# A change to a kernel

A Trainium2 kernel in raw Bass. Each change is traced through the code before it is run; then its result is given, and at the end why.

## The inputs

From the reference program:

~~~python
kernel_name = 'mk_seq_preln_d1_jaxref_r8_da3bb0'
~~~

The reference program's inputs, by name, type and shape:

~~~text
L0_attn_x: float32 [8, 512, 128]
L0_attn_Wq: float32 [128, 128]
L0_attn_bq: float32 [128]
L0_attn_Wk: float32 [128, 128]
L0_attn_bk: float32 [128]
L0_attn_Wv: float32 [128, 128]
L0_attn_bv: float32 [128]
L0_attn_Wo: float32 [128, 128]
L0_attn_bo: float32 [128]
L0_ffn_Wg_s: float32 [256, 128]
L0_ffn_Wu_s: float32 [256, 128]
L0_ffn_Wd_s: float32 [128, 256]
L0_ffn_Wg: float32 [8, 256, 128]
L0_ffn_Wu: float32 [8, 256, 128]
L0_ffn_Wd: float32 [8, 128, 256]
L0_ffn_Wr: float32 [8, 128]
L0_ffn_rb: float32 [8]
~~~

## The kernel

This version passes the check below. Parts that the changes do not touch are left out, as marked.

~~~python
from contextlib import ExitStack
import numpy as np
import concourse.bass as bass
from concourse import mybir
ALU = mybir.AluOpType
ACT = mybir.ActivationFunctionType
AX = mybir.AxisListType
F32 = mybir.dt.float32
F16 = mybir.dt.float16
U32 = mybir.dt.uint32
I32 = mybir.dt.int32
P = 128
ROWS, SEQ, DM = 8, 512, 128
HEADS, DK = 16, 8
GROUPS, PER = 4, 4
TT = SEQ // P
EXP, HID, CH = 9, 256, 2
ROUTED = EXP - 1
PAD = ROUTED + 6
EPS = 1e-5
GRID = 128.0
MAGIC_K, MAGIC_Q = 1.5 * 2.0 ** 15, 2.0 ** 15
KSCALE = 8.0
QSCALE = (GRID / KSCALE) * 30.0 / (np.sqrt(DK) * 2.0 * np.pi)
SIN_SCALE = -float(np.nextafter(np.float32(2.0 * np.pi / GRID), np.float32(0.0)))
PAIRS = HEADS // 2
SUM_ROW, BACK_ROW = 24, 25
def two_halves(hi, lo):
    bits = np.array([lo, hi], np.float16).view(np.float32)
    return float(bits[0])
TWO_MAGIC_Q = two_halves(MAGIC_Q, MAGIC_Q)
TWO_MAGIC_K = two_halves(MAGIC_K, MAGIC_K)
TWO_BACK_K = -two_halves(-MAGIC_K, -MAGIC_K)
XSCALE, WSCALE = 256.0, 64.0
HSCALE = 16.0
UNSCALE = 1.0 / (XSCALE * WSCALE)
DOWN_UNSCALE = 1.0 / (HSCALE * WSCALE)
WCOLS = 2 * HID + CH * DM
PIECES = WCOLS // P
GU_PIECES, D_PIECES = range(2 * CH), range(2 * CH, PIECES)
TO_WHOLE = 1.5 * 2.0 ** 23
SLOTS = 2 * GROUPS * TT
UNITS = SLOTS // 2
RING = 4
LAG = 4
LAST_SUMS = {0: 14, 2: 15}
TAIL = ROWS * SLOTS
TAIL_SUMS = {0: 14, 1: 15}
S_XT1, S_COPYX1, S_Q, S_SCALEQ, S_K, S_SCALEK, S_V = 1, 2, 3, 4, 8, 9, 11
S_QHI, S_QLO, S_KHI, S_KLO, S_PLACEV, S_KNEG = 5, 6, 10, 12, 13, 13
S_STOREQ, S_LOADQ, S_STOREK, S_LOADK = 7, 12, 14, 20
S_STATS1, S_AGGR1, S_POW1, S_APPLY1, S_ADDBO = 27, 28, 28, 29, 31
S_COPYO, S_OUT, S_RES, S_STATS2, S_AGGR2, S_POW2, S_APPLY2, S_XHI, S_XLO = 3, 6, 7, 8, 9, 9, 11, 14, 15
S_XT2, S_COPYX2, S_ROUTE, S_LOGIT, S_TANH, S_TOP, S_CHOOSE = 16, 17, 19, 20, 20, 21, 22
S_PREFIX, S_DISPATCH, S_SCATTER = 23, 24, 27
E_COPYO, E_OUT, E_RES, E_POW2, E_APPLY2, E_XHI, E_XLO = 1, 4, 5, 6, 8, 11, 13
E_XT2, E_COPYX2, E_ROUTE, E_LOGIT, E_TANH, E_TOP, E_CHOOSE = 16, 17, 20, 21, 21, 23, 25
E_TILES = 26
PLACE_AT = {1: 2, 3: 3, 9: 4, 11: 5, 17: 6, 19: 7}
FIRST_SHIFT = 2
DVE_COPIES = (0, 1, 2)
PREP_FIRST, PREP_EVERY = 12, 4
ROUTE_GROUPS = [(0, 1), (2, 3), (4, 5), (6,)]
DENSE = 7
GROUP_OF = {j: g for g, rows in enumerate(ROUTE_GROUPS) for j in rows}
GTILES = [2 * TT * len(rows) + ROUTED - 1 for rows in ROUTE_GROUPS]
MAXT = max(GTILES)
MAXN = TT * max(len(rows) for rows in ROUTE_GROUPS)
XT, GR, HR, HB, YR = 3, 2, 2, 4, 4
BATCH = 23
SETS = 3
def token_tile(g, j, t):
    return MAXN - TT * len(ROUTE_GROUPS[g]) + TT * ROUTE_GROUPS[g].index(j) + t
def scatter_slot(g, k):
    return SLOTS * (ROUTE_GROUPS[g][-1] + 1) + S_SCATTER + k + k // 2
SCATTERS = [2 * TT * len(rows) for rows in ROUTE_GROUPS]
SHARED, SPARSE, FULL = "shared", "sparse", "full"
def plan():
    shared = [(SLOTS * (j + 1) + S_COPYX2 + 3, (SHARED, j, t, None, 1)) for j in range(ROWS - 1) for t in range(TT)]
    sparse = [(scatter_slot(g, SCATTERS[g]) + 8, (SPARSE, g, i, None, 1)) for g in range(len(ROUTE_GROUPS)) for i in range(GTILES[g])]
    jobs, slots = [], []
    for a in range(SLOTS + 1, TAIL, 2):
        queue = sparse if sparse and sparse[0][0] <= a else shared
        if queue and queue[0][0] <= a:
            jobs.append(queue.pop(0)[1])
            slots.append(a)
    def in_twos(queue):
        out = []
        while queue:
            ready, (kind, row, t, e, _) = queue.pop(0)
            two = t % 2 == 0 and bool(queue) and queue[0][1][:3] == (kind, row, t + 1)
            if two:
                queue.pop(0)
            out.append((ready, (kind, row, t, e, 2 if two else 1)))
        return out
    sparse, late = in_twos(sparse), [job for _, job in in_twos(shared)]
    dense = [(SHARED, DENSE, t, None, 2) for t in range(0, TT, 2)] + [(FULL, DENSE, t, e, 2) for t in range(0, TT, 2) for e in range(ROUTED)]
    a = TAIL
    while sparse or late or dense:
        if sparse and sparse[0][0] <= a:
            jobs.append(sparse.pop(0)[1])
        elif late:
            jobs.append(late.pop(0))
        elif a >= TAIL + E_TILES and dense:
            jobs.append(dense.pop(0))
        else:
            a += 2
            continue
        slots.append(a)
        a += 2
    return jobs, slots
JOBS, GU_SLOT = plan()
NJ = len(JOBS)
GU_MAIN = sum(a < TAIL for a in GU_SLOT)
def down_slots():
    out = []
    for d, a in enumerate(GU_SLOT):
        if d < GU_MAIN and a + 6 >= TAIL:
            a = TAIL if a + 6 <= TAIL + 1 else out[-1] + 2
        else:
            a = a + 6
        out.append(max(a, out[-1]) if out else a)
    return out
D_SLOT = down_slots()
def down_homes():
    out = ["up"] * (GU_MAIN - 1) + ["gate"]
    for a in D_SLOT[GU_MAIN:]:
        out.append("r" if a >= TAIL + E_CHOOSE + 4 and out[-1] == "o" else "o")
    return out
D_HOME = down_homes()
ROUTED_JOBS = [d for d, job in enumerate(JOBS) if job[0] == SPARSE]
RANK = {d: r for r, d in enumerate(ROUTED_JOBS)}
LAST_JOB = {}
for _d, _job in enumerate(JOBS):
    LAST_JOB[_job[:2]] = _d
END = D_SLOT[-1] + 1
def batches():
    return [(g, a, min(a + BATCH, GTILES[g])) for g in range(len(ROUTE_GROUPS)) for a in range(0, GTILES[g], BATCH)]
BATCHES = batches()
LOADS = [(g, k, min(2, GTILES[g] - k)) for g in range(len(ROUTE_GROUPS)) for k in range(0, GTILES[g], 2)]
def load_of(d):
    _, g, t, _, _ = JOBS[d]
    return LOADS.index((g, t - t % 2, min(2, GTILES[g] - t + t % 2)))
LAST_OF_LOAD = {load_of(d): d for d in ROUTED_JOBS}
def row_slots():
    out = []
    for n, (g, _, _) in enumerate(LOADS):
        a = scatter_slot(g, SCATTERS[g]) + 1
        if n >= XT:
            a = max(a, GU_SLOT[LAST_OF_LOAD[n - XT]] + 1)
        out.append(max(a, out[-1]) if out else a)
    return out
ROW_SLOT = row_slots()
Y_SLOT = [D_SLOT[d] + 1 for d in ROUTED_JOBS]
LAST_RANK = [RANK[LAST_JOB[SPARSE, g]] for g in range(len(ROUTE_GROUPS))]
def gather_slots():
    taken = {scatter_slot(g, k) for g in range(len(ROUTE_GROUPS)) for k in range(SCATTERS[g])}
    out = []
    for g in range(len(ROUTE_GROUPS)):
        a, mine = Y_SLOT[LAST_RANK[g]] + 6, []
        while len(mine) < SCATTERS[g]:
            near = [a + d in taken for d in (-2, -1, 0, 1, 2)]
            if not (near[2] or near[0] and near[1] or near[1] and near[3] or near[3] and near[4]):
                mine.append(a)
                taken.add(a)
            a += 1
        out.append(mine)
    return out
GATHER_SLOT = gather_slots()
GATHERS_BEFORE = [sum(SCATTERS[:g]) for g in range(len(ROUTE_GROUPS))]
def combine_slot(g, row):
    last = GATHER_SLOT[g][2 * TT * (row + 1) - 1]
    if g == len(ROUTE_GROUPS) - 1:
        return last + 6
    return max(last + 8, TAIL + 16) if last + 8 >= TAIL else last + 8
END = max(END, combine_slot(len(ROUTE_GROUPS) - 1, 0) + TT + 3)
HI_ACT = [d for d in range(NJ) if d >= GU_MAIN]
_gathering = {a for slots in GATHER_SLOT for a in slots}
LO_DVE = [d for d in HI_ACT if GU_SLOT[d] + 2 in _gathering or GATHER_SLOT[-1][-1] <= GU_SLOT[d] <= GATHER_SLOT[-1][-1] + 3]
HI_DVE = [d for d in range(NJ) if d not in HI_ACT]
LO_POOL = [d for d in range(NJ) if d not in LO_DVE]
Y_ACT = [d for d in ROUTED_JOBS if D_SLOT[d] >= TAIL]
READ_DVE = [d for d in range(NJ) if d not in Y_ACT]
def at(slots):
    found = {}
    for i, a in enumerate(slots):
        found.setdefault(a, []).append(i)
    return found
GU_AT, D_AT = at(GU_SLOT), at(D_SLOT)
ROWS_AT, Y_AT = at(ROW_SLOT), at(Y_SLOT)
def first_use(g, first):
    return next(a for a, job in zip(GU_SLOT, JOBS) if job[:2] == (SPARSE, g) and job[2] + job[4] > first)
BATCH_AT = at([first_use(g, first) - 2 for g, first, _ in BATCHES])
TURNED = 6
for _j in range(ROWS - TURNED):
    assert GU_SLOT[LAST_JOB[SHARED, _j]] < SLOTS * (_j + TURNED + 1) + S_XT2
def scatters_at(a):
    return [(g, k // (2 * TT), k // 2 % TT, k % 2) for g in range(len(ROUTE_GROUPS))
            for k in range(SCATTERS[g]) if scatter_slot(g, k) == a]
def gathers_at(a):
    return [(g, k // (2 * TT), k // 2 % TT, k % 2) for g in range(len(ROUTE_GROUPS))
            for k, slot in enumerate(GATHER_SLOT[g]) if slot == a]
def combines_at(a):
    return [(g, row) for g, rows in enumerate(ROUTE_GROUPS) for row in range(len(rows)) if combine_slot(g, row) == a]
def combined_rows(g, row):
    return sum(len(rows) for rows in ROUTE_GROUPS[:g]) + row + 1
def prep_at(a):
    e, off = divmod(a - PREP_FIRST, PREP_EVERY)
    return e if 0 <= e < EXP and off == 0 else None
def sine_attention_moe_kernel(nc, x, wq, bq, wk, bk, wv, bv, wo, bo, wgu, wd, wr, rb, ident, out):
    with ExitStack() as ctx:
        def sb(name, shape, dt=F32):
            return ctx.enter_context(nc.sbuf_tensor(name, shape, dt))
        def ps(name, shape):
            return ctx.enter_context(nc.psum_tensor(name, shape, F32))
        def sem(name):
            return ctx.enter_context(nc.semaphore(name))
        def sems(name, n):
            return [sem(f"{name}{i}") for i in range(n)]
        def dram(name, shape, dt):
            return nc.dram_tensor(name, shape, dt, kind="Internal").ap()
        score = [ps(f"score{i}", [P, 2, SEQ]) for i in range(2)]
        tile_ps = ps("tile_ps", [P, 2, SEQ])
        o_ps, r_ps = (ps(n, [P, SEQ]) for n in ("o_ps", "r_ps"))
        sets = [tile_ps, score[0], score[1]]
        g_ps, d_ps = tile_ps[:, 0, :], tile_ps[:, 1, :]
        x_all = sb("x_all", [P, ROWS * TT * DM])
        keys = [sb(f"keys{i}", [P, PAIRS, SEQ], F16) for i in range(2)]
        queries = [sb(f"queries{i}", [P, PAIRS, SEQ], F16) for i in range(2)]
        magic, magic_sum, magic_back, two_back = (sb(n, [P, 1]) for n in ("magic", "magic_sum", "magic_back", "two_back"))
        vals = [sb(f"vals{i}", [P, TT, HEADS * 32]) for i in range(2)]
        attn = [sb(f"attn{i}", [P, PER, SEQ]) for i in range(RING)]
        wq_s, wk_s, wv_s, wo_s, id_s = (sb(n, [P, DM]) for n in ("wq_s", "wk_s", "wv_s", "wo_s", "id_s"))
        id16, upper, ones = (sb(n, [P, P], F16) for n in ("id16", "upper", "ones"))
        bv_s, bo_s = sb("bv_s", [P, DM]), sb("bo_s", [P, DM])
        bq_s, bk_s, bqs, bks = (sb(n, [P, 1]) for n in ("bq_s", "bk_s", "bqs", "bks"))
        wr_s, wr64, rb_s = sb("wr_s", [P, ROUTED]), sb("wr64", [P, ROUTED]), sb("rb_s", [P, ROUTED])
        wr_hi, wr_lo = sb("wr_hi", [P, ROUTED], F16), sb("wr_lo", [P, ROUTED], F16)
        stats = [sb(f"stats{i}", [P, TT, 6]) for i in range(2)]
        mv = [sb(f"mv{i}", [P, TT, 2]) for i in range(2)]
        var_eps = [sb(f"var_eps{i}", [P, TT]) for i in range(2)]
        rstd = [sb(f"rstd{i}", [P, TT]) for i in range(2)]
        minus_half = sb("minus_half", [P, TT])
        xn, xs = sb("xn", [P, TT, DM]), sb("xs", [P, TT, DM])
        xn_t = sb("xn_t", [P, SEQ])
        qf, kf = sb("qf", [P, SEQ]), sb("kf", [P, SEQ])
        q_parts, k_parts, k_minus = (sb(n, [P, 2, SEQ], F16) for n in ("q_parts", "k_parts", "k_minus"))
        o_t = sb("o_t", [P, SEQ])
        x_pack = [sb(f"x_pack{i}", [P, TT, 2 * DM], F16) for i in range(4)]
        x2_t = [sb(f"x2_t{i}", [P, 2 * SEQ], F16) for i in range(TURNED)]
        first_q, first_k = (x2_t[i][:, :].rearrange("p (h t) -> p h t", h=2) for i in range(2))
        put_q_hi, put_q_lo, put_k_hi, put_k_lo = (
            x_pack[i][:, :, :].rearrange("p t n -> p (t n)").rearrange("p (j m) -> p j m", j=PAIRS) for i in range(4))
        q_rest, k_rest = sb("q_rest", [P, 1]), sb("k_rest", [P, 1])
        w_hi, w_lo = ([sb(f"{n}{k}", [P, EXP, P], F16) for k in range(PIECES)] for n in ("w_hi", "w_lo"))
        xt = [sb(f"xt{i}", [P, 2, 2 * P], F16) for i in range(XT)]
        gate = [sb(f"gate{i}", [P, 2 * HID]) for i in range(GR)]
        hid = [sb(f"hid{i}", [P, 2 * HID]) for i in range(HR)]
# ... lines 259 to 274 left out
        before = sb("before", [P, ROUTED])
# ... lines 276 to 308 left out
        cleared, scattered, gathered = sem("cleared"), sem("scattered"), sems("gathered", 3)
        xt_loaded, y_stored = sems("xt_loaded", XT), sems("y_stored", YR)
        gu_done, gate_ready, hid_ready, hi_by_dve, hi_by_act, lo_by_pool, lo_by_dve, down_done, d_read, y_copied = (
            sem(n) for n in ("gu_done", "gate_ready", "hid_ready", "hi_by_dve", "hi_by_act", "lo_by_pool", "lo_by_dve", "down_done", "d_read", "y_copied"))
        half_summed, combined, out_stored = sem("half_summed"), sem("combined"), sem("out_stored")
        def x_row(b):
            return x_all[:, b * TT * DM:(b + 1) * TT * DM]
        def x_tile(b, t):
            return x_all[:, (b * TT + t) * DM:(b * TT + t + 1) * DM]
        block = ctx.enter_context(nc.Block())
        def in_chunks(half):
            return half.rearrange("p (c n) -> p c n", c=CH)
        def gu_banks(d):
            if d < GU_MAIN:
                return in_chunks(g_ps[:, 0:HID]), in_chunks(g_ps[:, HID:2 * HID])
            mine = sets[(d - GU_MAIN + 1) % SETS]
            n = JOBS[d][4]
            return tuple(in_chunks(mine[:, k, 0:n * HID]) for k in range(2))
        def first_ring(size):
            return (GU_MAIN % (2 * size) + 1) // 2
        def buffer_of(size, d):
            if d < GU_MAIN:
                return d % (2 * size) // 2
            return (d - GU_MAIN + first_ring(size)) % size
        def cells(ring, d):
            mine = ring[buffer_of(len(ring), d)]
            if d < GU_MAIN:
                return in_chunks(mine[:, d % 2 * HID:(d % 2 + 1) * HID])
            return in_chunks(mine[:, 0:JOBS[d][4] * HID])
        def last_in_cells(size, d):
            if d < GU_MAIN:
                return d - 2 * size if d >= 2 * size else None
            return max(i for i in range(d) if buffer_of(size, i) == buffer_of(size, d))
        def d_bank(d):
            home = {"up": d_ps, "gate": g_ps, "o": o_ps[:, :], "r": r_ps[:, :]}[D_HOME[d]]
            return home[:, 0:JOBS[d][4] * DM]
        def own(e):
            return ROUTED if e == 0 else e - 1
        def wait_hi(engine, d):
            if d in HI_ACT:
                engine.wait_ge(hi_by_act, HI_ACT.index(d) + 1)
            else:
                engine.wait_ge(hi_by_dve, HI_DVE.index(d) + 1)
        def wait_lo(engine, d):
            if d in LO_DVE:
                engine.wait_ge(lo_by_dve, LO_DVE.index(d) + 1)
            else:
                engine.wait_ge(lo_by_pool, LO_POOL.index(d) + 1)
        def wait_read(engine, d):
            if d in Y_ACT:
                engine.wait_ge(y_copied, Y_ACT.index(d) + 1)
            else:
                engine.wait_ge(d_read, READ_DVE.index(d) + 1)
        def back_rows(g, row):
            return 2 * MAXN if g == len(ROUTE_GROUPS) - 1 else row * 2 * TT
        def gathers_of(g, row):
            return gathered[2 if g == len(ROUTE_GROUPS) - 1 else row]
        def scattered_by(g):
            return 16 * (GATHERS_BEFORE[g] + SCATTERS[g])
        @block.sync
        def _(sync):
            x_tiles = x.rearrange("b (t p) d -> p b t d", p=P)
            out_rows = out.rearrange("b (t p) d -> p b t d", p=P)
            def load_x(b, loaded):
                sync.dma_start(x_row(b).rearrange("p (t d) -> p t d", t=TT), x_tiles[:, b]).then_inc(loaded, 16)
# ... lines 374 to 387 left out
            def load_heads(tile, three, four, pairs, loaded):
                for i in range(2):
                    for row, n, store in ((0, 3, three), (32, 4, four)):
                        heads = store.rearrange("(j i d) g t -> i (d g) j t", j=PAIRS, i=2)
                        row += 64 * i
                        sync.dma_start(tile[row:row + DK * n, pairs, :], heads[i][:, pairs, :]).then_inc(loaded, 16)
            def load_queries(n):
                sync.wait_ge(q_stored, 64 * n)
                if n == 1:
                    sync.wait_ge(magic_rows, 2)
                load_heads(queries[n % 2], q_three, q_four, slice(0, PAIRS), q_loaded)
            def load_keys(n):
                sync.wait_ge(k_stored, 64 * n)
                load_heads(keys[n % 2], k_three, k_four, slice(0, PAIRS), k_loaded)
# ... lines 402 to 408 left out
            def load_rows(n):
                g, tile, count = LOADS[n]
                sync.wait_ge(scattered, scattered_by(g))
                if n >= XT:
                    sync.wait_ge(gu_done, LAST_OF_LOAD[n - XT] + 1)
                sync.dma_start_transpose(xt[n % XT][:, :, 0:count * P],
                                         x_sorted[g % 2][tile * P:(tile + count) * P, :]).then_inc(xt_loaded[n % XT], 16)
            def clear(i):
                sync.wait_ge(zeroed, 1)
                sync.dma_start(x_sorted[i].rearrange("(t p) n -> p t n", p=P),
                               zeros[:, :].unsqueeze(1).broadcast_to([P, MAXT, 2 * DM])).then_inc(cleared, 16)
# ... lines 420 to 428 left out
            def store_row(j, count):
                sync.wait_ge(combined, count)
                sync.dma_start(out_rows[:, j], x_row(j).rearrange("p (t d) -> p t d", t=TT)).then_inc(out_stored, 16)
            def store_last(t):
                wait_read(sync, JOBS.index((FULL, DENSE, t, ROUTED - 1, 2)))
                sync.dma_start(out_rows[:, DENSE, t:t + 2], x_all[:, (DENSE * TT + t) * DM:(DENSE * TT + t + 2) * DM].rearrange("p (t d) -> p t d", t=2)).then_inc(out_stored, 16)
            load_x(0, ld_x0)
# ... lines 436 to 442 left out
            for a in range(END + 1):
# ... lines 444 to 455 left out
                if b + 1 < ROWS:
                    if ahead == S_STOREQ:
                        store_q(b + 1)
                    if ahead == S_LOADQ:
                        load_queries(b + 1)
                    if ahead == S_STOREK:
                        store_k(b + 1)
                    if ahead == S_LOADK:
                        load_keys(b + 1)
                e = prep_at(a - 3)
# ... lines 466 to 469 left out
                for t in range(0, TT, 2):
                    if D_SLOT[JOBS.index((FULL, DENSE, t, ROUTED - 1, 2))] == a:
                        store_last(t)
            sync.wait_ge(out_stored, 16 * (ROWS - 1 + TT // 2))
# ... lines 474 to 478 left out
        def _(pe):
# ... lines 480 to 490 left out
            def project_q(n, bank):
                pe.wait_ge(xt_ready, n + 1)
                pe.matmul(bank, wq_s[:, :], xn_t[:, :], start=True, stop=True).then_inc(q_done, 1)
            def project_k(n, bank):
                if n:
                    pe.wait_ge(qf_ready, n + 1)
                if n >= 2:
                    pe.wait_ge(x1_done, n - 1)
                pe.matmul(bank, wk_s[:, :], xn_t[:, :], start=True, stop=True).then_inc(k_done, 1)
# ... lines 500 to 569 left out
            def ranks(g):
                last = ROUTE_GROUPS[g][-1]
                t0 = token_tile(g, ROUTE_GROUPS[g][0], 0)
                picked = mask[g % 2]
                pe.wait_ge(mask_ready, last + 1)
                pe.wait_ge(logit_ready, last + 1)
                pe.matmul(r_ps[:, t0 * ROUTED:(MAXN + 1) * ROUTED], upper[:, :],
                          picked[:, t0:MAXN + 1, :].rearrange("p t e -> p (t e)"), start=True, stop=False, skip_group_check=True)
# ... lines 578 to 591 left out
            def piece(d, m, part):
                kind, row, t, e, _ = JOBS[d]
                if kind == SPARSE:
                    return part[:, :, :].rearrange("p e n -> p (e n)")[:, bass.ds(place_of[row, t + m], P)]
                return part[:, own(e + 1 if kind == FULL else 0), :]
# ... lines 597 to 606 left out
            def gate_up(d):
                kind, row, t, e, n = JOBS[d]
                if kind == SPARSE:
                    load = load_of(d)
                    first = t % 2 * P
                    pe.wait_ge(xt_loaded[load % XT], 16 * (load // XT + 1))
                    halves = [xt[load % XT][:, half, first:first + n * P] for half in range(2)]
                else:
                    pe.wait_ge(x2t_ready, row + 1)
# ... lines 616 to 645 left out
            def down(d):
# ... lines 647 to 654 left out
                if D_HOME[d] in D_HOME[:d]:
                    wait_read(pe, d - 1 - D_HOME[:d][::-1].index(D_HOME[d]))
                look_ahead(d, D_PIECES)
                his, los = cells(hid_hi, d), cells(hid_lo, d)
# ... lines 659 to 669 left out
            def put_heads(bank, hi_place, lo_place, pair, halves):
                pe.matmul(bank, hi_place[:, pair, :], halves[:, 0, :], start=True, stop=False)
                pe.matmul(bank, lo_place[:, pair, :], halves[:, 1, :], start=False, stop=True).then_inc(put_done, 1)
            def put_keys(pair, bank):
                put_heads(bank, put_k_hi, put_k_lo, pair, first_k)
            def put_queries(pair, bank):
                put_heads(bank, put_q_hi, put_q_lo, pair, first_q)
# ... lines 677 to 692 left out
            for a in range(END + 1):
# ... lines 694 to 722 left out
                if b + 1 < ROWS:
                    if ahead == S_XT1:
                        xt1(b + 1)
                    if ahead == S_Q:
                        project_q(b + 1, r_ps[:, :])
                    if ahead == S_K:
                        project_k(b + 1, r_ps[:, :])
                    if ahead == S_V:
                        project_v(b + 1, r_ps[:, :])
                if 1 <= b < ROWS:
                    if s == S_OUT:
                        project_out(b - 1)
                    if s == S_XT2:
                        xt2(b - 1)
                    if s == S_ROUTE:
                        route(b - 1)
                    if s == S_PREFIX and b - 1 in GROUP_OF and ROUTE_GROUPS[GROUP_OF[b - 1]][-1] == b - 1:
                        ranks(GROUP_OF[b - 1])
                if tail == E_XT2:
# ... lines 742 to 745 left out
        def _(act):
            def copy_xt(n):
                act.wait_ge(xt1_done, n + 1)
                if n:
                    act.wait_ge(v_done, n)
                act.activation(xn_t[:, :], r_ps[:, :], ACT.Copy).then_inc(xt_ready, 1)
            def scale_q(n, bank):
                act.wait_ge(q_done, n + 1)
                if n:
                    act.wait_ge(q_split, n)
                act.activation(qf[:, :], bank, ACT.Identity, bias=bqs[:, 0:1], scale=float(QSCALE)).then_inc(qf_ready, 1)
            def scale_k(n, bank):
                act.wait_ge(k_done, n + 1)
                if n:
                    act.wait_ge(k_split, n)
                act.activation(kf[:, :], bank, ACT.Identity, bias=bks[:, 0:1], scale=KSCALE).then_inc(kf_ready, 1)
# ... lines 762 to 768 left out
            def copy_o(j):
                act.wait_ge(summed, j * UNITS + UNITS)
                if j:
                    act.wait_ge(y_done, j)
                act.activation(o_t[:, :], o_ps[:, :], ACT.Copy).then_inc(o_ready, 1)
            def copy_x2(j):
                act.wait_ge(xt2_done, j + 1)
                act.activation(x2_t[j % TURNED][:, :], r_ps[:, :].bitcast(F16), ACT.Copy).then_inc(x2t_ready, 1)
            def tanh_half(j):
                act.wait_ge(logit_ready, j + 1)
                act.activation(tanh_z[:, :, :], logit[:, :, :], ACT.Tanh, scale=0.5).then_inc(tanh_ready, 1)
            def silu(d):
                act.wait_ge(gu_done, d + 1)
                if d >= GR:
                    act.wait_ge(hid_ready, d - GR + 1)
                act.activation(in_chunks(gate[d % GR][:, 0:JOBS[d][4] * HID]), gu_banks(d)[0], ACT.Silu, scale=UNSCALE).then_inc(gate_ready, 1)
            def hidden_hi(d):
                act.wait_ge(hid_ready, d + 1)
                act.wait_ge(down_done, last_in_cells(HB, d) + 1)
                act.activation(cells(hid_hi, d), cells(hid, d), ACT.Copy).then_inc(hi_by_act, 1)
            def copy_y(d):
                r, n = RANK[d], JOBS[d][4]
                act.wait_ge(down_done, d + 1)
                if r >= YR:
                    act.wait_ge(y_stored[r % YR], 16 * (r // YR))
                act.activation(y_sb[r % YR][:, 0:n * DM], d_bank(d), ACT.Copy).then_inc(y_copied, 1)
# ... lines 795 to 810 left out
            for a in range(END + 1):
# ... lines 812 to 824 left out
                if b + 1 < ROWS:
                    if ahead == S_COPYX1 and b not in DVE_COPIES:
                        copy_xt(b + 1)
                    if ahead == S_SCALEQ and b not in DVE_COPIES:
                        scale_q(b + 1, r_ps[:, :])
                    if ahead == S_SCALEK and b not in DVE_COPIES:
                        scale_k(b + 1, r_ps[:, :])
                if 1 <= b < ROWS:
                    if s == S_COPYO and b not in DVE_COPIES:
                        copy_o(b - 1)
                    if s == S_COPYX2 and b not in DVE_COPIES:
                        copy_x2(b - 1)
                    if s == S_TANH:
                        tanh_half(b - 1)
                if tail == E_COPYO:
# ... lines 840 to 845 left out
        def _(dve):
            def norm_stats(n, which):
                for t in range(TT):
                    ins = dve.bn_stats(stats[which][:, t, :], x_tile(n, t))
                ins.then_inc(stats_done[which], 1)
            def copy_xt(n):
                dve.wait_ge(xt1_done, n + 1)
                dve.wait_ge(v_done, n)
                dve.tensor_copy(xn_t[:, :], r_ps[:, :]).then_inc(xt_ready, 1)
            def scale_q(n):
                dve.wait_ge(q_done, n + 1)
                dve.wait_ge(q_split, n)
                dve.wait_ge(bias_ready, 2)
                dve.tensor_scalar(qf[:, :], r_ps[:, :], float(QSCALE), bqs[:, 0:1], ALU.mult, ALU.add).then_inc(qf_ready, 1)
            def scale_k(n):
                dve.wait_ge(k_done, n + 1)
                dve.wait_ge(k_split, n)
                dve.wait_ge(bias_ready, 2)
                dve.tensor_scalar(kf[:, :], r_ps[:, :], KSCALE, bks[:, 0:1], ALU.mult, ALU.add).then_inc(kf_ready, 1)
            def copy_o(j):
                dve.wait_ge(summed, j * UNITS + UNITS)
                if j:
                    dve.wait_ge(y_done, j)
                dve.tensor_copy(o_t[:, :], o_ps[:, :]).then_inc(o_ready, 1)
            def copy_x2(j):
                dve.wait_ge(xt2_done, j + 1)
                dve.tensor_copy(x2_t[j % TURNED][:, :], r_ps[:, :].bitcast(F16)).then_inc(x2t_ready, 1)
# ... lines 873 to 889 left out
            def norm_second(n, tiles):
                dve.wait_ge(rstd_ready[1], n + 1)
                for t in tiles:
                    ins = dve.tensor_scalar(xs[:, t, :], x_tile(n, t), mv[1][:, t, 0:1], rstd[1][:, t:t + 1], ALU.subtract, ALU.mult)
                ins.then_inc(xs_ready, 1)
# ... lines 895 to 903 left out
            def q_hi(n):
                dve.wait_ge(qf_ready, n + 1)
                if n >= 2:
                    dve.wait_ge(q_stored, 64 * (n - 1))
                halves = q_parts if n else first_q
                dve.tensor_copy(halves[:, 0, :], qf[:, :]).then_inc(q_hi_ready, 1)
            def q_lo(n):
                dve.wait_ge(q_hi_ready, n + 1)
                halves = q_parts if n else first_q
                dve.tensor_tensor(halves[:, 1, :], qf[:, :], halves[:, 0, :], ALU.subtract).then_inc(q_split, 1)
            def k_hi(n):
                dve.wait_ge(kf_ready, n + 1)
                if n >= 2:
                    dve.wait_ge(k_stored, 64 * (n - 1))
                halves = k_parts if n else first_k
                dve.tensor_copy(halves[:, 0, :], kf[:, :]).then_inc(k_hi_ready, 1)
            def k_lo(n):
                dve.wait_ge(k_hi_ready, n + 1)
                halves = k_parts if n else first_k
                dve.tensor_tensor(halves[:, 1, :], kf[:, :], halves[:, 0, :], ALU.subtract).then_inc(k_split, 1)
            def k_neg(n):
                dve.wait_ge(k_split, n + 1)
                dve.tensor_scalar(k_minus[:, :, :], k_parts[:, :, :], -1.0, None, ALU.mult).then_inc(k_negated, 1)
            def put(matrix, first, step, n, skip, sign):
                flat = matrix.rearrange("p j m -> p (j m)")
                dst = bass.AP(flat.tensor, flat.offset + first, [flat.ap[0], [64, HEADS], [step, DK], [skip, n]])
                src = id_s[:, :].rearrange("p (h d) -> p h d", d=DK).unsqueeze(3).broadcast_to([P, HEADS, DK, n])
                return dve.tensor_scalar(dst, src, sign, None, ALU.mult)
            def place_keys(pair, bank):
                dve.wait_ge(put_done, 1 + pair if pair < 2 else 2 * pair + 1)
                dve.tensor_scalar(keys[0][:, pair, :], bank, k_rest[:, 0:1], None, ALU.add).then_inc(k_placed, 1)
            def place_queries(pair, bank):
                dve.wait_ge(put_done, 2 * pair + 2)
                dve.tensor_scalar(queries[0][:, pair, :], bank, q_rest[:, 0:1], None, ALU.add).then_inc(q_placed, 1)
            def magic_queries(par):
                dve.memset(queries[par][:, :, :].rearrange("p h t -> p (h t)").bitcast(F32), TWO_MAGIC_Q).then_inc(magic_rows, 1)
            def magic_keys(par):
                dve.tensor_copy(keys[par][:, :, :].rearrange("p h t -> p (h t)").bitcast(F32),
                                magic[:, 0:1].broadcast_to([P, PAIRS * SEQ // 2])).then_inc(magic_rows, 1)
# ... lines 943 to 948 left out
            def residual(j):
                dve.wait_ge(y_done, j + 1)
                dve.wait_ge(res_ready, j + 1)
                dve.tensor_tensor(x_row(j), r_ps[:, :], x_row(j), ALU.add).then_inc(x1_done, 1)
                dve.wait_ge(x1_done, j + 1)
# ... lines 954 to 961 left out
            def pack_lo(j):
                dve.wait_ge(x_hi_ready, j + 1)
                mine = x_pack[j % 4]
                dve.tensor_tensor(mine[:, :, DM:2 * DM], xs[:, :, :], mine[:, :, 0:DM], ALU.subtract).then_inc(pack_ready, 1)
            def logits(j):
                dve.wait_ge(r_done, j + 1)
                bias = rb_s[:, :].unsqueeze(1).broadcast_to([P, TT, ROUTED])
                dve.scalar_tensor_tensor(out=logit[:, :, :], in0=r_ps[:, 0:TT * ROUTED].rearrange("p (t e) -> p t e", t=TT),
                                         scalar=UNSCALE, in1=bias, op0=ALU.mult, op1=ALU.add).then_inc(logit_ready, 1)
# ... lines 971 to 993 left out
            def settle(g, k):
                dve.wait_ge(place_step, 13 * g + k)
# ... lines 996 to 1013 left out
            def places(g):
                tiles = slice(token_tile(g, ROUTE_GROUPS[g][0], 0), MAXN)
                dve.wait_ge(pos_ready, g + 1)
                dve.scalar_tensor_tensor(out=chosen[:, tiles, :], in0=pos[:, tiles, :], scalar=1.0, in1=mask[g % 2][:, tiles, :],
                                         op0=ALU.add, op1=ALU.mult).then_inc(place_step, 1)
                settle(g, 8)
                dve.tensor_reduce(far[:, tiles], chosen[:, tiles, :], AX.X, ALU.max)
                dve.tensor_reduce(both[:, tiles], chosen[:, tiles, :], AX.X, ALU.add).then_inc(place_step, 1)
                settle(g, 9)
                dve.scalar_tensor_tensor(out=place[g][0][:, tiles], in0=both[:, tiles], scalar=-1.0, in1=far[:, tiles],
                                         op0=ALU.add, op1=ALU.subtract)
                dve.tensor_scalar(place[g][1][:, tiles], far[:, tiles], -1.0, None, ALU.add).then_inc(places_ready, 1)
            def tile_experts(g):
                nt = GTILES[g]
                ends = scan[3][0:1, ROUTED:].unsqueeze(1).broadcast_to([1, nt, ROUTED])
                dve.tensor_tensor(started[0:1, 0:nt, :], ends, tile_no[0:1, 0:nt].unsqueeze(2).broadcast_to([1, nt, ROUTED]), ALU.is_le).then_inc(place_step, 1)
                settle(g, 10)
                dve.tensor_reduce(passed[0:1, 0:nt], started[0:1, 0:nt, :], AX.X, ALU.add).then_inc(place_step, 1)
                settle(g, 11)
                dve.tensor_scalar(expert[g][0:1, 0:nt], passed[0:1, 0:nt], float(ROUTED - 1), float(P), ALU.min, ALU.mult).then_inc(experts_ready, 1)
            def shares(g):
                t0 = token_tile(g, ROUTE_GROUPS[g][0], 0)
                tiles, n = slice(t0, MAXN), MAXN - t0
                w = weight[g % 2][:, tiles, :]
                dve.tensor_tensor(is_far[:, tiles, :], chosen[:, tiles, :], far[:, tiles].unsqueeze(2).broadcast_to([P, n, ROUTED]), ALU.is_equal).then_inc(place_step, 1)
                settle(g, 12)
                dve.tensor_tensor(far_w[:, tiles, :], is_far[:, tiles, :], w, ALU.mult).then_inc(place_step, 1)
                settle(g, 13)
                dve.tensor_tensor(near_w[:, tiles, :], w, far_w[:, tiles, :], ALU.subtract).then_inc(shares_ready, 1)
                dve.tensor_reduce(share[g][1][:, tiles], far_w[:, tiles, :], AX.X, ALU.add)
                dve.wait_ge(shares_ready, 2 * g + 1)
                dve.tensor_reduce(share[g][0][:, tiles], near_w[:, tiles, :], AX.X, ALU.add).then_inc(shares_ready, 1)
            def hidden(d):
                dve.wait_ge(gate_ready, d + 1)
                before_it = last_in_cells(HR, d)
                if before_it is not None:
                    wait_lo(dve, before_it)
                dve.scalar_tensor_tensor(out=cells(hid, d), in0=gu_banks(d)[1], scalar=UNSCALE * HSCALE, in1=in_chunks(gate[d % GR][:, 0:JOBS[d][4] * HID]),
                                         op0=ALU.mult, op1=ALU.mult).then_inc(hid_ready, 1)
                if d in HI_ACT:
                    return
                dve.wait_ge(hid_ready, d + 1)
                before_it = last_in_cells(HB, d)
                if before_it is not None:
                    dve.wait_ge(down_done, before_it + 1)
                dve.tensor_copy(cells(hid_hi, d), cells(hid, d)).then_inc(hi_by_dve, 1)
            def hidden_lo(d):
                wait_hi(dve, d)
                dve.tensor_tensor(cells(hid_lo, d), cells(hid, d), cells(hid_hi, d), ALU.subtract).then_inc(lo_by_dve, 1)
            def read_down(d):
                kind, row, t, e, n = JOBS[d]
                dve.wait_ge(down_done, d + 1)
                here = d_bank(d)
                if kind == SPARSE:
                    r = RANK[d]
                    if r >= YR:
                        dve.wait_ge(y_stored[r % YR], 16 * (r // YR))
                    dve.tensor_copy(y_sb[r % YR][:, 0:n * DM], here).then_inc(d_read, 1)
                    return
                mine = x_all[:, (row * TT + t) * DM:(row * TT + t + n) * DM]
                if kind == SHARED:
                    dve.wait_ge(x1_done, row + 1)
                    dve.scalar_tensor_tensor(out=mine, in0=here, scalar=DOWN_UNSCALE, in1=mine, op0=ALU.mult, op1=ALU.add).then_inc(d_read, 1)
                    return
                dve.wait_ge(weight_ready, ROWS)
                wait_read(dve, JOBS.index((FULL, row, t, e - 1, 2) if e else (SHARED, row, t, None, 2)))
                for m in range(2):
                    ins = dve.scalar_tensor_tensor(out=x_tile(row, t + m), in0=here[:, m * DM:(m + 1) * DM], scalar=weight[len(ROUTE_GROUPS) % 2][:, t + m, e:e + 1],
                                                   in1=x_tile(row, t + m), op0=ALU.mult, op1=ALU.add)
                ins.then_inc(d_read, 1)
            def combine(g, row, t, c):
                j = ROUTE_GROUPS[g][row]
                if (t, c) == (0, 0):
                    dve.wait_ge(gathers_of(g, row), 16 * 2 * TT * (1 if g == len(ROUTE_GROUPS) - 1 else g + 1))
                    wait_read(dve, LAST_JOB[SHARED, j])
                    dve.wait_ge(shares_ready, 2 * g + 2)
                if c:
                    dve.wait_ge(half_summed, TT * (combined_rows(g, row) - 1) + t + 1)
                tile = token_tile(g, j, t)
                ins = dve.scalar_tensor_tensor(out=x_tile(j, t), in0=y_back[:, back_rows(g, row) + 2 * t + c, :], scalar=share[g][c][:, tile:tile + 1],
                                               in1=x_tile(j, t), op0=ALU.mult, op1=ALU.add)
                if c == 0:
                    ins.then_inc(half_summed, 1)
                elif t == TT - 1:
                    ins.then_inc(combined, 1)
            for matrix in (put_k_hi, put_k_lo, put_q_hi, put_q_lo):
                dve.memset(matrix.rearrange("p j m -> p (j m)").bitcast(F32), 0.0).then_inc(puts_clear, 1)
            dve.wait_ge(ld_x0, 16)
            norm_stats(0, 0)
            norm_aggr(0, 0)
            dve.wait_ge(ld_id, 16)
            dve.tensor_tensor(magic_sum[:, :], id_s[:, SUM_ROW:SUM_ROW + 1], id_s[:, 64 + SUM_ROW:64 + SUM_ROW + 1], ALU.add)
            dve.tensor_tensor(magic_back[:, :], id_s[:, BACK_ROW:BACK_ROW + 1], id_s[:, 64 + BACK_ROW:64 + BACK_ROW + 1], ALU.add).then_inc(magic_step, 1)
            dve.wait_ge(magic_step, 1)
            dve.tensor_tensor(q_rest[:, :], magic_sum[:, :], magic_back[:, :], ALU.add)
            dve.tensor_tensor(k_rest[:, :], magic_sum[:, :], magic_back[:, :], ALU.subtract)
            dve.tensor_scalar(two_back[:, :], magic_back[:, :], TWO_BACK_K, None, ALU.mult).then_inc(magic_step, 1)
            norm_first(0, (0, 1))
            norm_first(0, (2, 3))
            dve.wait_ge(magic_step, 2)
            dve.tensor_scalar(q_rest[:, :], q_rest[:, :], MAGIC_Q, None, ALU.mult)
            dve.tensor_scalar(k_rest[:, :], k_rest[:, :], MAGIC_K, None, ALU.mult)
            dve.scalar_tensor_tensor(out=magic[:, :], in0=magic_sum[:, :], scalar=TWO_MAGIC_K, in1=two_back[:, :],
                                     op0=ALU.mult, op1=ALU.subtract).then_inc(magic_step, 1)
            dve.wait_ge(puts_clear, 4)
            put(put_k_hi, 0, 3, 2, 2, 1.0)
            put(put_k_hi, 32, 4, 2, 2, -1.0)
            put(put_k_lo, 1, 3, 1, 1, 1.0)
            put(put_k_lo, 33, 4, 2, 2, -1.0)
            put(put_q_hi, 0, 3, 2, 1, 1.0)
            put(put_q_hi, 32, 4, 2, 1, 1.0)
            put(put_q_lo, 2, 3, 1, 1, 1.0)
            put(put_q_lo, 34, 4, 2, 1, 1.0).then_inc(puts_ready, 1)
            dve.wait_ge(magic_step, 3)
            k_hi(0)
            k_lo(0)
            q_hi(0)
            q_lo(0)
            place_keys(0, g_ps)
            place_keys(1, d_ps)
            dve.wait_ge(ld_small, 48)
            dve.wait_ge(consts, 1)
            place_v(0, score[1][:, 0, :])
            for a in range(END + 1):
                b, s = divmod(a, SLOTS)
                tail = a - TAIL
                ahead = s - FIRST_SHIFT if b == 0 else s
                for i in D_AT.get(a, ()):
                    if i in READ_DVE:
                        read_down(i)
                for i in GU_AT.get(a - 3, ()):
                    if i in LO_DVE:
                        hidden_lo(i)
                for i in GU_AT.get(a, ()) if b < ROWS else GU_AT.get(a - 1, ()):
                    if b < ROWS or i >= GU_MAIN:
                        hidden(i)
                if a in PLACE_AT:
                    place_keys(PLACE_AT[a], g_ps)
                    place_queries(PLACE_AT[a], d_ps)
                if a == 0:
                    dve.wait_ge(ld_x1, 16)
                    norm_stats(1, 0)
                    norm_aggr(1, 0)
                if a == 2:
                    norm_first(1, (0, 1))
                    norm_first(1, (2, 3))
                if a == 5:
                    magic_queries(1)
                if a == 7:
                    magic_keys(1)
                if b + 1 < ROWS:
                    if ahead == S_QHI:
                        q_hi(b + 1)
                    if ahead == S_QLO:
                        q_lo(b + 1)
                    if ahead == S_KHI:
                        k_hi(b + 1)
                    if ahead == S_PLACEV:
                        place_v(b + 1, r_ps[:, :])
                    if ahead == S_KLO:
                        k_lo(b + 1)
                    if ahead == S_KNEG:
                        k_neg(b + 1)
                if b in DVE_COPIES:
                    if ahead == S_COPYX1:
                        copy_xt(b + 1)
                    if ahead == S_SCALEQ:
                        scale_q(b + 1)
                    if ahead == S_SCALEK:
                        scale_k(b + 1)
                    if b and s == S_COPYO:
                        copy_o(b - 1)
                    if b and s == S_COPYX2:
                        copy_x2(b - 1)
                if b + 2 < ROWS:
                    if s == S_STATS1:
                        dve.wait_ge(ld_x, 16 * (b + 1))
                        norm_stats(b + 2, 0)
                    if s == S_AGGR1:
                        norm_aggr(b + 2, 0)
                    if s in (S_APPLY1, S_APPLY1 + 1):
                        norm_first(b + 2, (0, 1) if s == S_APPLY1 else (2, 3))
                if 1 <= b < ROWS:
                    j = b - 1
                    last = j in GROUP_OF and ROUTE_GROUPS[GROUP_OF[j]][-1] == j
                    if s == S_RES:
                        residual(j)
                    if s == S_STATS2:
                        norm_stats(j, 1)
                    if s == S_AGGR2:
                        norm_aggr(j, 1)
                    if s in (S_APPLY2, S_APPLY2 + 1):
                        norm_second(j, (0, 1) if s == S_APPLY2 else (2, 3))
                    if s == S_XHI:
                        pack_hi(j)
                    if s == S_XLO:
                        pack_lo(j)
                    if s == S_LOGIT:
                        logits(j)
                    if s == S_TOP:
                        top_two(j)
                    if s == S_CHOOSE:
                        choose(j)
                    if last and s == S_DISPATCH:
                        parts(GROUP_OF[j])
                    if last and s == S_DISPATCH + 1:
                        places(GROUP_OF[j])
                    if last and s == S_DISPATCH + 2:
                        tile_experts(GROUP_OF[j])
                    if last and s == S_DISPATCH + 7:
                        shares(GROUP_OF[j])
                if tail == E_RES:
                    residual(ROWS - 1)
                    norm_stats(ROWS - 1, 1)
                    norm_aggr(ROWS - 1, 1)
                if tail in (E_APPLY2, E_APPLY2 + 1):
                    norm_second(ROWS - 1, (0, 1) if tail == E_APPLY2 else (2, 3))
                if tail == E_XHI:
                    pack_hi(ROWS - 1)
                if tail == E_XLO:
                    pack_lo(ROWS - 1)
                if tail == E_LOGIT:
                    logits(ROWS - 1)
                if tail == E_TOP:
                    top_two(ROWS - 1)
                if tail == E_CHOOSE:
                    choose(ROWS - 1)
                e = prep_at(a - 2)
                if e is not None:
                    split_weights(e)
                for t in range(TT):
                    for g, row in combines_at(a - t):
                        combine(g, row, t, 0)
                    for g, row in combines_at(a - t - 1):
                        combine(g, row, t, 1)
        @block.gpsimd
        def _(pool):
            def inv_sqrt(n, which):
                pool.wait_ge(var_ready[which], n + 1)
                pool.tensor_tensor(rstd[which][:, :], var_eps[which][:, :], minus_half[:, :], ALU.pow).then_inc(rstd_ready[which], 1)
            def add_bo(n):
                pool.wait_ge(xn_ready, 2 * n + 2)
                row = x_row(n).rearrange("p (t d) -> p t d", t=TT)
                pool.tensor_tensor(row, row, bo_s[:, :].unsqueeze(1).broadcast_to([P, TT, DM]), ALU.add).then_inc(res_ready, 1)
            def weights_hi(e):
                pool.wait_ge(staged[e % 2], 32 * (e // 2 + 1))
                for k in range(PIECES):
                    ins = pool.tensor_scalar(w_hi[k][:, own(e), :], stage[e % 2][:, k * P:(k + 1) * P], WSCALE, 1.0, ALU.mult, ALU.mult)
                ins.then_inc(w_hi_ready, 1)
            def hidden_lo(d):
                wait_hi(pool, d)
                pool.tensor_tensor(cells(hid_lo, d), cells(hid, d), cells(hid_hi, d), ALU.subtract).then_inc(lo_by_pool, 1)
            def scatter(g, row, t, c):
                j = ROUTE_GROUPS[g][row]
                tile = token_tile(g, j, t)
                if (row, t, c) == (0, 0, 0):
                    pool.wait_ge(places_ready, g + 1)
                    pool.wait_ge(cleared, 32)
                pool.indirect_dma_start(out=x_sorted[g % 2], out_offset=bass.IndirectOffsetOnAxis(ap=place[g][c][:, tile:tile + 1], axis=0),
                                        in_=x_pack[j % 4][:, t, :], in_offset=None).then_inc(scattered, 16)
            def gather(g, row, t, c):
                j = ROUTE_GROUPS[g][row]
                tile = token_tile(g, j, t)
                if (row, t, c) == (0, 0, 0):
                    for i in range(YR):
                        pool.wait_ge(y_stored[i], 16 * len(range(i, LAST_RANK[g] + 1, YR)))
                if (t, c) == (0, 0) and 0 < g < len(ROUTE_GROUPS) - 1:
                    pool.wait_ge(combined, combined_rows(g - 1, row))
                pool.indirect_dma_start(out=y_back[:, back_rows(g, row) + 2 * t + c, :], out_offset=None, in_=y_sorted[g % 2],
                                        in_offset=bass.IndirectOffsetOnAxis(ap=place[g][c][:, tile:tile + 1], axis=0)).then_inc(gathers_of(g, row), 16)
            pool.memset(minus_half[:, :], -0.5)
            pool.memset(vals[0][:, :, :], 0.0)
            pool.memset(vals[1][:, :, :], 0.0).then_inc(consts, 1)
            pool.wait_ge(consts, 1)
            inv_sqrt(0, 0)
            pool.wait_ge(xn_ready, 2)
            pool.memset(wanted[:, :, :], -1.0)
            pool.memset(prob[:, :, :], -1.0)
            for i in range(2):
                pool.memset(mask[i][:, :, :], 0.0)
            for k in range(4):
                pool.memset(scan[k][:, :], 0.0)
            pool.memset(ones[:, :], 1.0)
            pool.memset(zeros[:, :], 0.0).then_inc(zeroed, 1)
            pool.iota(tile_no[:, :], [[1, MAXT]], base=0, channel_multiplier=0, allow_small_or_imprecise_dtypes=True)
            pool.iota(lane[:, :], [[1, P]], base=0, channel_multiplier=-1, allow_small_or_imprecise_dtypes=True).then_inc(lanes, 1)
            inv_sqrt(1, 0)
            pool.wait_ge(lanes, 1)
            pool.tensor_scalar(upper[:, :], lane[:, :], 0.0, 1.0, ALU.is_gt, ALU.mult)
            pool.wait_ge(ld_id, 16)
            pool.tensor_scalar(id16[:, :], id_s[:, :], 1.0, 1.0, ALU.mult, ALU.mult).then_inc(consts, 1)
            pool.wait_ge(ld_r, 16)
            pool.tensor_scalar(wr64[:, :], wr_s[:, :], WSCALE, 1.0, ALU.mult, ALU.mult).then_inc(table_step, 1)
            pool.wait_ge(table_step, 1)
            pool.tensor_scalar(wr_hi[:, :], wr64[:, :], 1.0, 1.0, ALU.mult, ALU.mult).then_inc(table_step, 1)
            pool.wait_ge(table_step, 2)
            pool.tensor_tensor(wr_lo[:, :], wr64[:, :], wr_hi[:, :], ALU.subtract).then_inc(consts, 1)
            pool.wait_ge(ld_small, 48)
            add_bo(0)
            add_bo(1)
            for a in range(END + 1):
                b, s = divmod(a, SLOTS)
                for i in GU_AT.get(a, ()) if b < ROWS else GU_AT.get(a - 2, ()):
                    if i in LO_POOL and (b < ROWS or i >= GU_MAIN):
                        hidden_lo(i)
                if 1 <= b < ROWS and s == S_POW2:
                    inv_sqrt(b - 1, 1)
                if a - TAIL == E_POW2:
                    inv_sqrt(ROWS - 1, 1)
                if b + 2 < ROWS:
                    if s == S_POW1:
                        inv_sqrt(b + 2, 0)
                    if s == S_ADDBO:
                        add_bo(b + 2)
                e = prep_at(a)
                if e is not None:
                    weights_hi(e)
                for which in scatters_at(a):
                    scatter(*which)
                for which in gathers_at(a):
                    gather(*which)
def kernel(L0_attn_x, L0_attn_Wq, L0_attn_bq, L0_attn_Wk, L0_attn_bk, L0_attn_Wv, L0_attn_bv, L0_attn_Wo, L0_attn_bo,
           L0_ffn_Wg_s, L0_ffn_Wu_s, L0_ffn_Wd_s, L0_ffn_Wg, L0_ffn_Wu, L0_ffn_Wd, L0_ffn_Wr, L0_ffn_rb):
    import concourse.bacc as _bacc
    from concourse.bass_utils import run_bass_kernel_spmd as _run
    order = np.arange(DM).reshape(PER, GROUPS, DK).transpose(1, 0, 2).reshape(-1)
    gate = np.concatenate([np.asarray(L0_ffn_Wg_s)[None], np.asarray(L0_ffn_Wg)]).transpose(0, 2, 1)
    up = np.concatenate([np.asarray(L0_ffn_Wu_s)[None], np.asarray(L0_ffn_Wu)]).transpose(0, 2, 1)
    down = np.concatenate([np.asarray(L0_ffn_Wd_s)[None], np.asarray(L0_ffn_Wd)]).transpose(0, 2, 1)
    arrays = {
        "x": np.asarray(L0_attn_x),
        "wq": np.asarray(L0_attn_Wq)[order].T, "bq": np.asarray(L0_attn_bq)[order].reshape(DM, 1),
        "wk": np.asarray(L0_attn_Wk)[order].T, "bk": np.asarray(L0_attn_bk)[order].reshape(DM, 1),
        "wv": np.asarray(L0_attn_Wv).T, "bv": np.asarray(L0_attn_bv),
        "wo": np.asarray(L0_attn_Wo).T, "bo": np.asarray(L0_attn_bo),
        "wgu": np.concatenate([gate, up], axis=2), "wd": down,
        "wr": np.asarray(L0_ffn_Wr).T, "rb": np.asarray(L0_ffn_rb),
        "ident": np.eye(P, dtype=np.float32),
    }
    nc = _bacc.Bacc("TRN2", target_bir_lowering=False, num_devices=1)
    arrays = {f"in_{n}": np.ascontiguousarray(a) for n, a in arrays.items()}
    args = [nc.dram_tensor(n, a.shape, mybir.dt.from_np(a.dtype), kind="ExternalInput").ap() for n, a in arrays.items()]
    out = nc.dram_tensor("out", (ROWS, SEQ, DM), F32, kind="ExternalOutput").ap()
    sine_attention_moe_kernel(nc, *args, out)
    return _run(nc, [arrays], core_ids=[0]).results[0]["out"]
~~~

## The check

Each version is built for the chip and then run in the instruction-level simulator with its race detector on. The run must end, and the outputs must be finite and agree with the reference within bounds. A version can fail by a data race, a semaphore race, a deadlock, NaN or inf, wrong values, a read of memory that it has not written, or a refusal by the build. The simulator fills memory that was never written with NaN and refuses most reads of bytes that still belong to an earlier tile. The race detector takes semaphore waits and drains, with what follows from them, as order. Queue order serves between TensorE's matmuls and transposes, except in the row-tile case below; on another engine it does not order a compute instruction's write after an earlier compute instruction's read, whatever the distance. It also counts as data races, when nothing orders them, two engines on one PSUM bank and 32-partition quadrant, reads included; two matmuls from different row tiles of one tiling mode into one bank and quadrant; and two Pool instructions in which different Q7 cores both read or both write the same 16 partitions, the cores being counted from each operand's start partition. A wait on an engine's compute instruction covers its earlier compute instructions. Most reads of SBUF or PSUM bytes last written under another tensor's name are refused, padding included.

## Change 1, to the kernel above

~~~diff
--- before.py
+++ after.py
@@ -46,13 +46,13 @@
 LAST_SUMS = {0: 14, 2: 15}
 TAIL = ROWS * SLOTS
 TAIL_SUMS = {0: 14, 1: 15}
-S_XT1, S_COPYX1, S_Q, S_SCALEQ, S_K, S_SCALEK, S_V = 1, 2, 3, 4, 8, 9, 11
-S_QHI, S_QLO, S_KHI, S_KLO, S_PLACEV, S_KNEG = 5, 6, 10, 12, 13, 13
-S_STOREQ, S_LOADQ, S_STOREK, S_LOADK = 7, 12, 14, 20
+S_XT1, S_COPYX1, S_Q, S_SCALEQ, S_K, S_SCALEK, S_V = 1, 2, 3, 4, 9, 10, 11
+S_QHI, S_QLO, S_KHI, S_KLO, S_PLACEV, S_KNEG = 5, 6, 11, 12, 13, 14
+S_STOREQ, S_LOADQ, S_STOREK, S_LOADK = 7, 12, 15, 20
 S_STATS1, S_AGGR1, S_POW1, S_APPLY1, S_ADDBO = 27, 28, 28, 29, 31
 S_COPYO, S_OUT, S_RES, S_STATS2, S_AGGR2, S_POW2, S_APPLY2, S_XHI, S_XLO = 3, 6, 7, 8, 9, 9, 11, 14, 15
-S_XT2, S_COPYX2, S_ROUTE, S_LOGIT, S_TANH, S_TOP, S_CHOOSE = 16, 17, 19, 20, 20, 21, 22
-S_PREFIX, S_DISPATCH, S_SCATTER = 23, 24, 27
+S_XT2, S_COPYX2, S_ROUTE, S_LOGIT, S_TANH, S_TOP, S_CHOOSE = 17, 18, 20, 21, 21, 22, 23
+S_PREFIX, S_DISPATCH, S_SCATTER = 25, 26, 28
 E_COPYO, E_OUT, E_RES, E_POW2, E_APPLY2, E_XHI, E_XLO = 1, 4, 5, 6, 8, 11, 13
 E_XT2, E_COPYX2, E_ROUTE, E_LOGIT, E_TANH, E_TOP, E_CHOOSE = 16, 17, 20, 21, 21, 23, 25
 E_TILES = 26
@@ -1220,7 +1220,7 @@
                         places(GROUP_OF[j])
                     if last and s == S_DISPATCH + 2:
                         tile_experts(GROUP_OF[j])
-                    if last and s == S_DISPATCH + 7:
+                    if last and s == S_DISPATCH + 5:
                         shares(GROUP_OF[j])
                 if tail == E_RES:
                     residual(ROWS - 1)
~~~

### Trace

1. Hunk 1 moves slot constants. K, SCALEK, KHI become 9, 10, 11; KNEG 14; STOREK 15 (`r_ps`, `kf`, `k_parts`, `k_minus`). XT2 through CHOOSE go one later (`r_ps`, `x2_t`, `logit`). PREFIX is 25, DISPATCH 26, SCATTER 28; through `plan()`, SCATTER alters JOBS and the slot tables. Hunk 2 calls `shares` at DISPATCH+5.

2. Hunk 2: 24+7 = 31 and 26+5 = 31, so `shares` stays put. DVE still runs parts (26), places (27), tile_experts (28), shares (31). `settle` uses 8, 9, 10, 11, 12, 13 in that order, so the counts hold.

3. K chain. `project_k` at 9 waits `x1_done >= n - 1`; residual(b-1) at slot 7 gives b = n-1. `scale_k` at 10 waits `k_done`, `k_hi` at 11 waits `kf_ready`, `k_lo` at 12, `k_neg` at 14 waits `k_split`. Does `project_v` at 11 overwrite `r_ps` before `scale_k` at 10 has read it? Its body is left out. SCALEK at 10 precedes V at 11 on every queue, so such a wait has no cycle, matching COPYX1 2 → Q 3.

4. Can `load_keys` (slot 20) overwrite keys still being read? It waits `k_stored, 64 * n`; `store_k` is left out, but its data hangs on `k_done` of a later `project_k`, which covers more earlier PE work than before. Block 0 has K at s=11 and V at s=13, after `magic_keys` at 7.

5. `r_ps` later: place_v reads at 13, pack_lo runs at 15, xt2 at 17, copy at 18, route at 20, logits at 21, ranks at 25 (waiting `mask_ready` and `logit_ready`), parts at 26. For groups 0 and 1 the next writer is xt1 at slot 1 of the next block; its data need norm_first at 29 and 30, queued on DVE after parts. In the tail, parts(3) is at 250 and project_out at 260; `down(74)` at 258 waits the DVE read of job 73 at 256, which covers parts.

6. `plan()`. Shared rows become ready at 53+32j, formerly 52+32j; the odd slots agree. Group 0 sparse is ready at 64+28+24+8 = 124, so row 2 fills 117..123 and sparse fills 125..169. Row 3 takes 171..177, row 4 181..187, group 1 189..233, row 5 235..241, row 6 245..251, group 2 tiles 0 and 1 at 253 and 255. GU_MAIN = 4+4+4+23+4+4+23+4+4+2 = 76; formerly 76 too. Ring parity is unchanged.

7. Tail: group 2 pairs (2,3)..(20,21), then 22, at 256..276; group 3 at 278..292; dense 294..328. The formerly late row 6 tile is now job 73 at 251, so `late` is empty. Does job 73 break `down_slots`? 251+6 = 257 gives 256, then 258 and 260. It is SHARED, so it falls in READ_DVE; `wait_read` chooses `d_read`. Its wait `x1_done >= 7` is met by residual(6) at 231. Pair loads match `(2, 2, 2)` in LOADS.

8. Scatters of group 3 lie at 252, 253, 255, 256, 258, 259, 261, 262, and places(3) at 251 precedes them. Group 1 gathers start at 246: 246, 247, 249, 250, then 264..280. Its combines are at 276 and 288; group 2 gathers at 289..311, combines 307 and 319; group 3 gathers 313..323, combine 329. Row order for `half_summed` holds. Gather (2, row 1) at 301 waits `combined` from 288..292; no cycle.

9. Is `x_sorted` reused too early? Group 2 scatters at 220 and group 0's last gate_up is 169; group 3 at 252 against 233. `places` follows DVE `hidden` of those jobs, which waits ACT's `gate_ready`, itself behind `gu_done`. `x_pack` for rows 0 and 1 is scattered by 114, while row 4 packs at 174; the waits in pack_hi are left out, the margin being 60 slots. The TURNED assertion reads 59 < 241 for j=0.

10. Pool at slot 28 runs `inv_sqrt(b+2)`, then the scatter waiting on DVE slot 27. DVE's norm_aggr at 28 follows places and waits on no scatter, so no cycle arises. PE's look_up for group 2 lands at 251, past group 1's last down at 239.

11. No fault is found in the printed lines. The riskiest access is `project_v` writing `r_ps` one slot after `scale_k`, its wait unseen; next is job 73 moving to a DVE read, closed by `wait_read`. A pass is expected.

Verdict before the run: it passes the check (chance of passing: 87 in 100).

### Result

The version failed with a semaphore race.

~~~text
SemaphoreRace: Pool (I-11733) increments semaphore 176:scattered from 768 to 784 and is not ordered after SP (I-409)'s wait for it >= 768, which can be met by Pool (I-11634) (incremented it to 528), Pool (I-11639) (incremented it to 544), Pool (I-11644) (incremented it to 560), Pool (I-11647) (incremented it to 576), Pool (I-11652) (incremented it to 592), Pool (I-11657) (incremented it to 608), Pool (I-11662) (incremented it to 624), Pool (I-11665) (incremented it to 640), Pool (I-11670) (incremented it to 656), Pool (I-11677) (incremented it to 672), Pool (I-11682) (incremented it to 688), Pool (I-11685) (incremented it to 704), Pool (I-11690) (incremented it to 720), Pool (I-11695) (incremented it to 736), Pool (I-11700) (incremented it to 752), Pool (I-11703) (incremented it to 768) and also by Pool (I-11639) (incremented it to 544), Pool (I-11644) (incremented it to 560), Pool (I-11
~~~

## Trying a fix

The message says that Pool's increment of `scattered` to 784 has no order after SP's wait for 768. `SCATTERS` is 16, 16, 16, 8, so 768 is group 2's `scattered_by` in `load_rows`, and 784 is group 3's first scatter. The message is cut in its second list. Queue order on Pool does not order the DMAs' completions. The order came from a group 2 job: SP's wait, transpose load, `gate_up`, `hidden`, then Pool's `hidden_lo`, printed before `scatter` in a slot. Formerly the job was ready at 192+27+24+8 = 251 and the scatter stood at 251. With `S_SCATTER` 28 the scatter is at 252, but readiness 252 rounds to odd slot 253. A repair must put the scatter at or after that job. Value 27 restores both to 251 and keeps the proven job table. Groups 1 and 2 scatter at 155 and 219, past first jobs at 123 and 187.

~~~diff
--- before.py
+++ after.py
@@ -53,5 +53,5 @@
 S_COPYO, S_OUT, S_RES, S_STATS2, S_AGGR2, S_POW2, S_APPLY2, S_XHI, S_XLO = 3, 6, 7, 8, 9, 9, 11, 14, 15
 S_XT2, S_COPYX2, S_ROUTE, S_LOGIT, S_TANH, S_TOP, S_CHOOSE = 17, 18, 20, 21, 21, 22, 23
-S_PREFIX, S_DISPATCH, S_SCATTER = 25, 26, 28
+S_PREFIX, S_DISPATCH, S_SCATTER = 25, 26, 27
 E_COPYO, E_OUT, E_RES, E_POW2, E_APPLY2, E_XHI, E_XLO = 1, 4, 5, 6, 8, 11, 13
 E_XT2, E_COPYX2, E_ROUTE, E_LOGIT, E_TANH, E_TOP, E_CHOOSE = 16, 17, 20, 21, 21, 23, 25
~~~

Pool reaches `hidden_lo` of group 2's first job at 251 before group 3's first scatter, so the increment to 784 follows SP's wait. `S_COPYX2` 18 still gives the same odd slots, so `JOBS` matches the passing version. Scatters now share slot 27 with `places`; Pool waits `places_ready`, and DVE needs nothing later from Pool, so no cycle appears. The remaining risk is the change's moved `r_ps` users, whose waits are partly left out. Chance of passing: 86 in 100.

The patched version passed the check.

The run confirms that `S_SCATTER` 27 cures the race; the patched version was not run on a chip. It gives up the one-slot delay of the scatters, so a group's first scatter shares its slot with `places`. The cause's "must put the scatter at or after that job" is too strong: a wait in `scatter` on `gu_done` for that job would also give the order. That is the place to mend, since order still hangs on slot constants. In the patched version `places` gives the order as well: it now stands at 251, where DVE runs `hidden` of that job before it, and `scatter` waits for `places_ready`.

## Why change 1 failed

The deciding rule is that a further increment is safe when it is ordered after the wait, or after the increments which that wait counted. Before the change, in the printed lines, only `hidden_lo` in the same slot gave that order, since `places` stood at 249, before `hidden` of that job.

A chip is exposed too: the Trainium skill's DMA page says that DMAs in flight on one semaphore can fill a count early. Ten slots since group 2's last scatter (242) order nothing.

The trace in hindsight. Step 8 missed it: "Scatters of group 3 lie at 252, 253, 255, 256, 258, 259, 261, 262, and places(3) at 251 precedes them." It checked that the scatter's operand was ready, but never followed `scattered`, which counts all groups and which SP waits on. Step 6 had already put group 2's first job at 253, one slot after that scatter. Setting the two numbers side by side shows the Pool order of `hidden_lo` and `scatter` reversing.

Step 9 compared 252 only with group 1's last job at 233, the right test for `x_sorted[1]` but not for the shared counter. Step 10 considered Pool only for deadlock. Step 11 then ranked `project_v` and job 73 as the risks, neither of which the message concerns. The job slots of step 6, on which the case turns, hold.

To carry over. When slot constants move, take each semaphore that several batches of DMAs increment and find the wait that holds the next batch's first increment behind the consumer's wait for the previous total, or behind the increments which that wait counts; here it was only an unrelated `hidden_lo` in the same slot.
